# Conditioned transformer block with softmax attention and gated feed-forward, in batch groups

A Trainium2 kernel in raw Bass, and a series of changes to it. Each change is traced through the code, then its result is given.

The batch is cut into G groups of NB = 4 items, and each group runs normalisation, attention over 16 heads and a gated feed-forward with residuals. All five engines unroll one common schedule of beats T; `due` lists which group and piece of a stage falls on a beat, with BEATS = 8 beats between groups and a hand-ordered prologue for the first groups. Products land in named PSUM banks (`proj`, `pv`, `tok`, `ffn`) and the wider `score` and `raw`, which several stages share in turn; queries and keys are split into bf16 parts and stacked by DMA, and a transposed row maximum enters the scores through extra rows. Every hand-over is a semaphore count: an engine waits until the readers of a buffer have raised the count that frees it.

## The inputs

The reference program's inputs, by name, type and shape:

~~~text
x: float32 [32, 128, 128]
cond_256: float32 [32, 32]
L0_cond_Wq: float32 [128, 128]
L0_cond_Wk: float32 [128, 128]
L0_cond_Wv: float32 [128, 128]
L0_cond_Wo: float32 [128, 128]
L0_cond_g1w: float32 [128, 32]
L0_cond_g1b: float32 [128]
L0_cond_b1w: float32 [128, 32]
L0_cond_b1b: float32 [128]
L0_cond_g2w: float32 [128, 32]
L0_cond_g2b: float32 [128]
L0_cond_b2w: float32 [128, 32]
L0_cond_b2b: float32 [128]
L0_cond_gate_w: float32 [512, 128]
L0_cond_hid_w: float32 [512, 128]
L0_cond_out_w: float32 [128, 512]
~~~

## The kernel

This version passes the check below. Parts that the changes do not touch are left out, as marked.

~~~python
from contextlib import ExitStack
import concourse.bass as bass
from concourse import mybir
ALU = mybir.AluOpType
ACT = mybir.ActivationFunctionType
AX = mybir.AxisListType
F32 = mybir.dt.float32
F32R = mybir.dt.float32r
BF16 = mybir.dt.bfloat16
EPS = 1e-6
def bass_cond_transformer_block(
    nc: bass.Bass,
    x: bass.AP,
    cond: bass.AP,
    mod_w: bass.AP,
    mod_b: bass.AP,
    attn_w: bass.AP,
    ffn_in_w: bass.AP,
    ffn_out_w: bass.AP,
    out: bass.AP,
):
    L, B, D = x.shape
    DT = cond.shape[0]
    H = 16
    DH = D // H
    HC = ffn_out_w.shape[1]
    NB = 4
    G = B // NB
    W = NB * L
    HALVES = 2
    HH = H // HALVES
    HQ = 4
    BEATS = 2 * NB
    BW = HALVES * HQ * L
    WIN = 2
    PB = NB // WIN
    PW = PB * L
    PIECES = WIN * HC
    VW = 32
    VROW = HH * VW + DH
    DEN = HALVES * DH
    PARTS = 3
    Q_PART = [0, 0, 0, 1, 1, 2]
    K_PART = [0, 1, 2, 0, 1, 0]
    NBUF = 3
    VBUF = 2
    PBUF = 3
    MB = NB // 2
    MROWS = H * MB
    HALF_ROWS = 64
    RAW_ROWS = 62
    SHIFT = RAW_ROWS
    STK = 16 * 2 * len(Q_PART)
    SCALE = float(DH) ** -0.5
    assert D == 128 and L == 128 and W == 512 and B % (2 * NB) == 0 and H * DH == D and HC == 4
    MEAN, INV1, SCALE1, XT1, HI1 = -30, -28, -26, -23, -15
    VALUE, KEY, QUERY = -7, -14, -13
    STACK = -12
    RAW, MAXT = -7, -3
    PV = 1
    OT, TR2, NORM, TRO, WO, X1, INV2, XT2, HI2, RESID = 2, 2, 2, 3, 3, 4, 5, 6, 7, 6
    FFN, OUT, FINAL, WSTEP = 10, 15, 17, HC + 1
    LAST = BEATS * (G - 1) + FINAL + WSTEP
    SPREAD = BEATS * G + RAW + 1 - FFN
    ctx = ExitStack()
    with ctx:
        def sb(name, shape, dt=F32):
            return ctx.enter_context(nc.sbuf_tensor(name, shape, dt))
        def bank(name, width=512):
            return ctx.enter_context(nc.psum_tensor(name, [128, width], F32))
        def sem(name):
            return ctx.enter_context(nc.semaphore(name))
        cond_s = sb("cond_s", [DT, B])
        mod_w_s = sb("mod_w_s", [DT, 4, D])
        mod_b_s = sb("mod_b_s", [D, 4])
        attn_w_s = sb("attn_w_s", [D, 4, D])
        ffn_in_s = sb("ffn_in_s", [D, 2, HC * 128])
        ffn_out_s = sb("ffn_out_s", [128, HC, D])
        qk_hi = sb("qk_hi", [D, 2, D], F32R)
        qk_lo = sb("qk_lo", [D, 2, D], F32R)
        ffn_hi = sb("ffn_hi", [D, 2, HC * 128], F32R)
        ffn_lo = sb("ffn_lo", [D, 2, HC * 128], F32R)
        mod = sb("mod", [D, 4, B])
        ident = sb("ident", [128, 128])
        mhalf = sb("mhalf", [128, NB])
        zero = sb("zero", [128, 1])
        ones = sb("ones", [H * NB, L], BF16)
        x_s = sb("x_s", [L, B * D])
        sqx = sb("sqx", [L, NB, D])
        sq1 = sb("sq1", [L, NB])
        ms1 = sb("ms1", [L, NB])
        inv1 = sb("inv1", [L, NB])
        xs1 = sb("xs1", [L, 2, NB, D])
        xn1 = sb("xn1", [D, 3, NB, L])
        xn1_hi = sb("xn1_hi", [D, W], F32R)
        xn1_lo = sb("xn1_lo", [D, W], F32R)
        qp = sb("qp", [D, 2, PARTS, W], BF16)
        kp = sb("kp", [D, 2, PARTS, W], BF16)
# ... lines 99 to 126 left out
        ffn = bank("ffn")
        proj = bank("proj")
        s_x = [sem("s_xin0"), sem("s_xin1")]
        s_xrest = sem("s_xrest")
# ... lines 131 to 140 left out
        s_zeroq, s_zerok = [sem(f"s_zeroq{u}") for u in range(NBUF)], [sem(f"s_zerok{u}") for u in range(NBUF)]
        s_modp, s_mod, s_whi, s_wlo = sem("s_modp"), sem("s_mod"), sem("s_whi"), sem("s_wlo")
        s_sq1 = sem("s_sq1")
        s_ms1, s_inv1, s_xs1, s_xt1, s_xn1, s_hi1, s_lo1 = (sem("s_ms1"), sem("s_inv1"), sem("s_xs1"), sem("s_xt1"),
                                                            sem("s_xn1"), sem("s_hi1"), sem("s_lo1"))
        s_v, s_va = sem("s_v"), sem("s_va")
        s_q, s_qhi, s_qrest, s_qmid, s_qlo = sem("s_q"), sem("s_qhi"), sem("s_qrest"), sem("s_qmid"), sem("s_qlo")
        s_k, s_khi, s_krest, s_kmid, s_klo = sem("s_k"), sem("s_khi"), sem("s_krest"), sem("s_kmid"), sem("s_klo")
        s_raw, s_max, s_maxT, s_shi, s_slo = sem("s_raw"), sem("s_max"), sem("s_maxT"), sem("s_shi"), sem("s_slo")
        s_score, s_exp, s_pv, s_ot, s_tr2, s_rden = (sem("s_score"), sem("s_exp"), sem("s_pv"), sem("s_ot"),
                                                     sem("s_tr2"), sem("s_rden"))
        s_o, s_oTp, s_oT, s_wo, s_x1 = sem("s_o"), sem("s_oTp"), sem("s_oT"), sem("s_wo"), sem("s_x1")
        s_ms2, s_inv2, s_xs2, s_xt2, s_xn2, s_hi2, s_lo2 = (sem("s_ms2"), sem("s_inv2"), sem("s_xs2"), sem("s_xt2"),
                                                            sem("s_xn2"), sem("s_hi2"), sem("s_lo2"))
        s_up, s_tanh, s_gated, s_h, s_y, s_resid, s_fin = (sem("s_up"), sem("s_tanh"), sem("s_gated"), sem("s_h"),
                                                           sem("s_y"), sem("s_resid"), sem("s_fin"))
        def buf(g):
            return g % NBUF
        def stacked(g):
            return STK * (g // NBUF + 1)
        def shifted(g):
            return 32 * (g // NBUF + 1)
        def vbuf(g):
            return g % VBUF
        def tile_rows(e, n):
            return slice(HALF_ROWS * e, HALF_ROWS * e + n)
        def batch_cols(t):
            return slice((t // 2) * L, (t // 2) * L + L)
        def pair_cols(e, j):
            return slice((e * HQ + j) * L, (e * HQ + j + 1) * L)
        def due(T, first, n=1, every=1, since=0, floor=None):
            out = []
            for g in range(since, G):
                for i in range(n):
                    at = BEATS * g + first + every * i
                    if T == (at if floor is None else max(at, floor)):
                        out.append((g, i))
            return out
        def early(g):
            return g == 2
        def xt1_dst(g, b):
            if g < 2:
                return (score[:, 0:L], score[:, 512:512 + L], raw[:, 0:L], raw[:, 512:512 + L])[b]
            return (tok, ffn)[b % 2][:, 0:L] if early(g) else score[:, (b % 2) * 512:(b % 2) * 512 + L]
        def raw_dst(g, t):
            return score if g == 0 and t % 2 and t < BEATS - 1 else raw
        def key_dst(g):
            return pv if g == 1 else proj
        def query_dst(g):
            return (ffn, tok, proj)[min(g, 2)]
        def ffn_dst(n):
            return ffn[:] if n < SPREAD else (raw[:, 0:512], raw[:, 512:1024], ffn[:])[(n - SPREAD) % 3]
        def out_dst(g, w):
            return score[:, 0:512] if g == G - 1 and w == WIN - 1 else proj[:]
        def scores_in(T):
            return T if 0 <= T < BEATS * G else None
        def window_cols(g, w):
            return bass.ds(g * W + w * PB * D, PB * D)
        block = ctx.enter_context(nc.Block())
        @block.sync
        def _(sp):
            def stack_rows(g, dst, parts, part_of, part, ready):
                sp.wait_ge(ready, g + 1)
                for r in range(len(part_of)):
                    if part_of[r] == part:
                        sp.dma_start(dst[buf(g)][r::DH, :, :].rearrange("p h w -> p (h w)"),
                                     parts[:, g % 2, part, :]).then_inc(s_stack[buf(g)], 16)
            def shift_rows(g, half):
                for b in range(MB):
                    for i, ready in enumerate((s_shi, s_slo)):
                        sp.wait_ge(ready, 2 * g + half + 1)
                        sp.dma_start(qs[buf(g)][SHIFT + i::HALF_ROWS, :, (MB * half + b) * L:(MB * half + b + 1) * L],
                                     shift[H * b:H * (b + 1), half, i, :]).then_inc(
                                         s_shiftrow[buf(g)][MB * half + b], 16)
            def store(g, w):
                sp.wait_ge(s_fin, WIN * g + w + 1)
                sp.dma_start(out.rearrange("l b d -> l (b d)")[:, window_cols(g, w)],
                             x_s[:, window_cols(g, w)]).then_inc(s_out, 16)
            def stack(g):
                if g >= NBUF:
                    sp.wait_ge(s_score, BEATS * (g - NBUF + 1))
                else:
                    sp.wait_ge(s_zeroq[g], 1)
# ... lines 224 to 250 left out
            for T in range(LAST + 1):
                for g, w in due(T, FINAL, WIN, WSTEP):
                    store(g, w)
                for g, half in due(T, MAXT, 2, HQ):
                    shift_rows(g, half)
                for g, _ in due(T, STACK, since=2):
                    stack(g)
            sp.wait_ge(s_out, 16 * WIN * G)
        @block.tensor
        def _(pe):
            def split_product(dst, w_hi, w_lo, v_hi, v_lo):
                pe.matmul(dst, w_hi, v_hi, start=True, stop=False)
                pe.matmul(dst, w_hi, v_lo, start=False, stop=False)
                return pe.matmul(dst, w_lo, v_hi, start=False, stop=True)
            def a_transpose(g, b, T=None):
                pe.wait_ge(s_xs1, g + 1)
                if T is not None:
                    if scores_in(T) is not None:
                        pe.wait_ge(s_exp, T + 1)
                elif g == 1:
                    pe.wait_ge(s_xn1, b + 1)
                elif early(g):
                    pe.wait_ge(s_xn1, NB * g + max(b - 1, 0))
                    pe.wait_ge(s_qrest, 2)
                pe.transpose(xt1_dst(g, b), xs1[:, g % 2, b, :], ident[:]).then_inc(s_xt1, 1)
            def a_values(g):
                pe.wait_ge(s_xn1, NB * (g + 1))
                if g == 0:
                    pe.wait_ge(s_attnw, 16)
                    pe.wait_ge(s_krest, 1)
                elif g == 1:
                    pe.wait_ge(s_va, 1)
                else:
                    pe.wait_ge(s_qrest, g + 1)
                if g >= 3:
                    pe.wait_ge(s_fin, WIN * (g - 3) + 1)
                for b in range(NB):
                    mm = pe.matmul(proj[:, b * L:(b + 1) * L], xn1[:, g % 3, b, :], attn_w_s[:, 2, :],
                                   start=True, stop=True)
                mm.then_inc(s_v, 1)
            def a_key(g):
                pe.wait_ge(s_lo1, 2 * (g + 1))
                if g == 0:
                    pe.wait_ge(s_wlo, 1)
                elif g > 1:
                    pe.wait_ge(s_va, g)
                split_product(key_dst(g)[:], qk_hi[:, 1, :], qk_lo[:, 1, :], xn1_hi[:], xn1_lo[:]).then_inc(s_k, 1)
            def a_query(g):
                if g == 1:
                    pe.wait_ge(s_mod, 4)
                elif g > 1:
                    pe.wait_ge(s_krest, g + 1)
                split_product(query_dst(g)[:], qk_hi[:, 0, :], qk_lo[:, 0, :], xn1_hi[:], xn1_lo[:]).then_inc(s_q, 1)
            def b_raw(g, t):
                if t == 0:
                    pe.wait_ge(s_stack[buf(g)], stacked(g))
                if g == 0:
                    if t == 0:
                        pe.wait_ge(s_xn1, 2 * NB)
                    if t == BEATS - 1:
                        pe.wait_ge(s_max, t)
                    elif t >= 2:
                        pe.wait_ge(s_max, t - 1)
                else:
                    pe.wait_ge(s_max, BEATS * g + t)
                for j in range(HQ):
                    for e in range(HALVES):
                        h8 = HQ * (t % 2) + j
                        mm = pe.matmul(raw_dst(g, t)[:, pair_cols(e, j)],
                                       qs[buf(g)][tile_rows(e, RAW_ROWS), h8, batch_cols(t)],
                                       ks[buf(g)][tile_rows(e, RAW_ROWS), h8, batch_cols(t)], start=True, stop=True)
                mm.then_inc(s_raw, 1)
            def b_maxT(g, half):
                pe.wait_ge(s_max, BEATS * g + HQ * (half + 1))
                if g == 0 and half == 0:
                    pe.wait_ge(s_nmax0, 2)
                    pe.wait_ge(s_krest, 2)
                pe.transpose(pv[:, 3 * L:4 * L], nmax[g % 2][:, half * 128:half * 128 + 128],
                             ident[:]).then_inc(s_maxT, 1)
            def c_score(g, t):
                if t % 2 == 0:
                    pe.wait_ge(s_shiftrow[buf(g)][t // 2], shifted(g))
                if t == 0 and g < NBUF:
                    pe.wait_ge(s_onerows[g], 32)
                if g == 0 and t == 0:
                    pe.wait_ge(s_max, BEATS - 2)
                for f, b in due(BEATS * g + t - 1, XT1, NB, 2, since=3):
                    pe.wait_ge(s_xn1, NB * f + b + 1)
                if BEATS * g + t > 0:
                    pe.wait_ge(s_exp, BEATS * g + t)
                for j in range(HQ):
                    for e in range(HALVES):
                        h8 = HQ * (t % 2) + j
                        mm = pe.matmul(score[:, pair_cols(e, j)],
                                       ks[buf(g)][tile_rows(e, HALF_ROWS), h8, batch_cols(t)],
                                       qs[buf(g)][tile_rows(e, HALF_ROWS), h8, batch_cols(t)], start=True, stop=True)
                mm.then_inc(s_score, 1)
            def c_pv(g, t, T):
                if t == 0:
                    pe.wait_ge(s_va, g + 1)
                pe.wait_ge(s_exp, BEATS * g + t + 1)
                for f, i in due(T - 1, XT2, NB, 2):
                    pe.wait_ge(s_xn2, NB * f + i + 1)
                for f, half in due(T - 1, MAXT, 2, HQ):
                    pe.wait_ge(s_slo, 2 * f + half + 1)
                for e in range(HALVES):
                    for j in range(HQ):
                        at = e * HH * VW + (HQ * (t % 2) + j) * VW
                        mm = pe.matmul(pv[VW * j:VW * j + VW, (t % 2) * L:(t % 2 + 1) * L],
                                       va[vbuf(g)][:, t // 2, at:at + VW], p_s[:, (BEATS * g + t) % PBUF, pair_cols(e, j)],
                                       start=(e == 0), stop=(e == HALVES - 1))
                mm.then_inc(s_pv, 1)
            def c_tr2(g, i):
                pe.wait_ge(s_ot, NB * g + i + 1)
                if NB * g + i > 0:
                    pe.wait_ge(s_x1, NB * g + i)
                for r in range(2):
                    mm = pe.transpose(tok[:, r * L:(r + 1) * L], ot_s[:, i % 2, r * L:(r + 1) * L], ident[:])
                mm.then_inc(s_tr2, 1)
            def c_tro(g, i):
                pe.wait_ge(s_o, NB * g + i + 1)
                pe.transpose(tok[:, 2 * L:3 * L], o_s[:], ident[:]).then_inc(s_oTp, 1)
            def c_wo(g, i):
                pe.wait_ge(s_oT, NB * g + i + 1)
                pe.matmul(tok[:, 3 * L:4 * L], oT_s[:], attn_w_s[:, 3, :], start=True, stop=True).then_inc(s_wo, 1)
            def d_xt2(g, i, T):
                pe.wait_ge(s_xs2, NB * g + i + 1)
                if g == G - 1 and i > 0:
                    pe.wait_ge(s_xn2, NB * g + i)
                for f, n in due(T, OT, NB, 2):
                    pe.wait_ge(s_ot, NB * f + n + 1)
                pe.transpose(pv[:, 2 * L:3 * L], xs2[:, i, :], ident[:]).then_inc(s_xt2, 1)
            def d_gate_up(g, p):
                w, ch = divmod(p, HC)
                if g == 0 and p == 0:
                    pe.wait_ge(s_wlo, 2)
                if ch == 0:
                    pe.wait_ge(s_lo2, NB * g + PB * (w + 1))
                n = PIECES * g + p
                if 0 < n < SPREAD:
                    pe.wait_ge(s_h, n)
                elif SPREAD <= n < SPREAD + 2:
                    pe.wait_ge(s_max, BEATS * G)
                elif n >= SPREAD + 2:
                    pe.wait_ge(s_h, n - 2)
                cs = slice(ch * 128, ch * 128 + 128)
                hi, lo = (x[:, PB * w:PB * (w + 1), :].rearrange("d b l -> d (b l)") for x in (xn2_hi, xn2_lo))
                split_product(ffn_dst(n)[:, 0:PW], ffn_hi[:, 0, cs], ffn_lo[:, 0, cs], hi, lo)
                split_product(ffn_dst(n)[:, PW:2 * PW], ffn_hi[:, 1, cs], ffn_lo[:, 1, cs], hi, lo).then_inc(s_up, 1)
            def d_out(g, w, half):
                if g == 0 and w == 0 and half == 0:
                    pe.wait_ge(s_ffnout, 16)
                if half == 0:
                    pe.wait_ge(s_qrest, min(g + 4 + w, G))
                    pe.wait_ge(s_va, min(g + 3 + w, G))
                    if g == G - 1 and w == WIN - 1:
                        pe.wait_ge(s_exp, BEATS * G)
                    elif g + w > 0:
                        pe.wait_ge(s_fin, WIN * g + w)
                pe.wait_ge(s_h, PIECES * g + HC * w + 2 * half + 2)
                for ch in (2 * half, 2 * half + 1):
                    for b in range(PB):
                        mm = pe.matmul(out_dst(g, w)[:, b * D:(b + 1) * D], hT[:, HC * w + ch, b * L:(b + 1) * L],
                                       ffn_out_s[:, ch, :], start=(ch == 0 and b == 0), stop=(ch == HC - 1),
                                       skip_group_check=True)
                mm.then_inc(s_y, 1)
            pe.wait_ge(s_modw, 32)
            for i in range(4):
                mm = pe.matmul(tok[:, i * B:(i + 1) * B], mod_w_s[:, i, :], cond_s[:], start=True, stop=True)
            mm.then_inc(s_modp, 1)
            pe.wait_ge(s_mod, 4)
            pe.wait_ge(s_ident, 1)
            for b in range(NB):
                a_transpose(0, b)
            a_key(0)
            a_query(0)
            for b in range(NB):
                a_transpose(1, b)
            a_key(1)
            a_query(1)
            b_raw(0, 0)
            b_raw(0, 1)
            b_raw(0, 2)
            b_raw(0, 3)
            b_raw(0, 4)
            b_maxT(0, 0)
            b_raw(0, 5)
            a_transpose(2, 0)
            a_transpose(2, 1)
            a_values(0)
            a_transpose(2, 2)
            b_raw(0, 6)
            a_transpose(2, 3)
            for T in range(LAST + 1):
                for g, t in due(T, 0, BEATS):
                    c_score(g, t)
                for g, t in due(T, RAW, BEATS):
                    b_raw(g, t)
                for g, t in due(T, PV, BEATS):
                    c_pv(g, t, T)
                for g, i in due(T, TRO, NB, 2):
                    c_tro(g, i)
                for g, p in due(T, FFN, PIECES):
                    d_gate_up(g, p)
                for g, half in due(T, MAXT, 2, HQ):
                    b_maxT(g, half)
                for g, b in due(T, XT1, NB, 2, since=3):
                    a_transpose(g, b, T)
                for w in range(WIN):
                    for g, half in due(T, OUT + WSTEP * w, 2):
                        d_out(g, w, half)
                for g, i in due(T, WO, NB, 2):
                    c_wo(g, i)
                for g, i in due(T, XT2, NB, 2):
                    d_xt2(g, i, T)
                for g, i in due(T, TR2, NB, 2):
                    c_tr2(g, i)
                for g, _ in due(T, VALUE, since=1):
                    a_values(g)
                for g, _ in due(T, KEY, since=2):
                    a_key(g)
                for g, _ in due(T, QUERY, since=2):
                    a_query(g)
        @block.scalar
        def _(act):
            def a_mean(g):
                act.wait_ge(s_xrest, 16)
                act.wait_ge(s_inv1, g)
                for b in range(NB):
                    act.activation(sqx[:, b, :], x_s[:, bass.ds(g * W + b * D, D)], ACT.Square, scale=float(D) ** -0.5,
                                   accum_out=sq1[:, b:b + 1]).then_inc(s_sq1, 1)
            def a_norm(g, b):
                act.wait_ge(s_xt1, NB * g + b + 1)
                if b == 0 and g >= 3:
                    act.wait_ge(s_v, g - 2)
                    act.wait_ge(s_lo1, 2 * (g - 2))
                act.activation(xn1[:, g % 3, b, :], xt1_dst(g, b), ACT.Identity,
                               scale=mod[:, 0, bass.ds(g * NB + b, 1)],
                               bias=mod[:, 1, bass.ds(g * NB + b, 1)]).then_inc(s_xn1, 1)
            def a_values(g):
                act.wait_ge(s_v, g + 1)
                if g < VBUF:
                    act.wait_ge(s_va0[g], 3)
                else:
                    act.wait_ge(s_pv, BEATS * (g - VBUF + 1))
                heads = va[vbuf(g)][:].rearrange("l b (e q) -> l (b e) q", e=HALVES)[:, :, 0:HH * VW]
                act.activation(heads.rearrange("l n (h v) -> l n h v", v=VW)[:, :, :, 0:DH],
                               proj[:].rearrange("l (n h d) -> l n h d", h=HH, d=DH), ACT.Copy).then_inc(s_va, 1)
            def a_high(g, ready, src, dst, done):
                act.wait_ge(ready, g + 1)
                if g > 1:
                    act.wait_ge(s_stack[buf(g - 2)], stacked(g - 2))
                act.activation(dst[:, g % 2, 0, :], src[:], ACT.Copy).then_inc(done, 1)
            def a_middle(g, ready, rest, dst, done):
                act.wait_ge(ready, g + 1)
                act.activation(dst[:, g % 2, 1, :], rest[:], ACT.Copy).then_inc(done, 1)
            def c_exp(g, t):
                n = BEATS * g + t
                act.wait_ge(s_score, n + 1)
                if n >= PBUF:
                    act.wait_ge(s_pv, n - PBUF + 1)
                act.activation(p_s[:, n % PBUF, :], score[:], ACT.Exp, scale=SCALE).then_inc(s_exp, 1)
            def c_ot(g, i):
                act.wait_ge(s_pv, BEATS * g + 2 * i + 2)
                if NB * g + i >= 2:
                    act.wait_ge(s_tr2, NB * g + i - 1)
                act.activation(ot_s[:, i % 2, :], pv[:, 0:2 * L], ACT.Copy).then_inc(s_ot, 1)
            def c_oT(g, i):
                act.wait_ge(s_oTp, NB * g + i + 1)
                if NB * g + i > 0:
                    act.wait_ge(s_wo, NB * g + i)
                act.activation(oT_s[:], tok[:, 2 * L:3 * L], ACT.Copy).then_inc(s_oT, 1)
            def d_norm(g, i):
                act.wait_ge(s_xt2, NB * g + i + 1)
                if g > 0:
                    act.wait_ge(s_lo2, NB * (g - 1) + i + 1)
                act.activation(xn2[:, i, :], pv[:, 2 * L:3 * L], ACT.Identity,
                               scale=mod[:, 2, bass.ds(g * NB + i, 1)],
                               bias=mod[:, 3, bass.ds(g * NB + i, 1)]).then_inc(s_xn2, 1)
            def d_tanh(g, p):
                n = PIECES * g + p
                if n == 0:
                    act.wait_ge(s_table, 1)
                act.wait_ge(s_up, n + 1)
                if n >= 2:
                    act.wait_ge(s_gated, n - 1)
                act.activation(th[:, p % 2, :], ffn_dst(n)[:, 0:PW], ACT.Tanh, scale=0.5).then_inc(s_tanh, 1)
            def zero_fill(dst, done):
                act.activation(dst, zero[:].to_broadcast([128, dst.shape[1]]), ACT.Copy).then_inc(done, 1)
            def stack_high_queries():
                act.wait_ge(s_qhi, 1)
                act.wait_ge(s_zeroq[0], 1)
                for r in range(len(Q_PART)):
                    if Q_PART[r] == 0:
                        act.dma_start(qs[0][r::DH, :, :].rearrange("p h w -> p (h w)"),
                                      qp[:, 0, 0, :]).then_inc(s_stack[0], 16)
# ... lines 547 to 558 left out
            for b in range(NB):
                a_norm(0, b)
            a_high(0, s_k, key_dst(0), kp, s_khi)
            a_middle(0, s_krest, k_rest, kp, s_kmid)
            a_high(0, s_q, query_dst(0), qp, s_qhi)
            a_norm(1, 0)
# ... lines 565 to 568 left out
            a_norm(1, 3)
            a_high(1, s_k, key_dst(1), kp, s_khi)
            a_high(1, s_q, query_dst(1), qp, s_qhi)
            a_middle(1, s_krest, k_rest, kp, s_kmid)
            a_middle(1, s_qrest, q_rest, qp, s_qmid)
            a_mean(2)
# ... lines 575 to 581 left out
            for T in range(LAST + 1):
                for g, _ in due(T, KEY + 1, since=2):
                    a_high(g, s_k, key_dst(g), kp, s_khi)
                for g, _ in due(T, QUERY + 1, since=2):
                    a_high(g, s_q, query_dst(g), qp, s_qhi)
                for g, t in due(T, 0, BEATS):
                    c_exp(g, t)
                for g, i in due(T, OT, NB, 2):
                    c_ot(g, i)
                for g, _ in due(T, KEY + 1, since=2):
                    a_middle(g, s_krest, k_rest, kp, s_kmid)
                for g, i in due(T, TRO, NB, 2):
                    c_oT(g, i)
                for g, p in due(T, FFN, PIECES):
                    d_tanh(g, p)
                for g, _ in due(T, MEAN, since=4):
                    a_mean(g)
                for g, i in due(T, XT2, NB, 2):
                    d_norm(g, i)
                for g, b in due(T, XT1, NB, 2, since=3):
# ... lines 602 to 607 left out
        def _(dve):
            def a_mean(g):
                dve.wait_ge(s_x[g], 16)
                dve.wait_ge(s_inv1, g)
                for b in range(NB):
                    xb = x_s[:, bass.ds(g * W + b * D, D)]
                    dve.scalar_tensor_tensor(out=sqx[:, b, :], in0=xb, scalar=1.0 / D, in1=xb,
                                             op0=ALU.mult, op1=ALU.mult, accum_out=sq1[:, b:b + 1]).then_inc(s_sq1, 1)
            def a_hi(g, n):
                dve.wait_ge(s_xn1, NB * g + 2 * n + 2)
                if n == 0 and g > 0:
                    dve.wait_ge(s_q, g)
                    dve.wait_ge(s_lo1, 2 * g)
                dve.tensor_copy(xn1_hi[:, 2 * n * L:2 * (n + 1) * L],
                                xn1[:, g % 3, 2 * n:2 * n + 2, :].rearrange("d b l -> d (b l)")).then_inc(s_hi1, 1)
            def a_rest(g, src, parts, rest, high, lowest, done):
                dve.wait_ge(high, g + 1)
                if g > 0:
                    dve.wait_ge(lowest, g)
                dve.tensor_tensor(rest[:], src[:], parts[:, g % 2, 0, :], ALU.subtract).then_inc(done, 1)
            def lowest_first(rest, parts, mid, done):
                dve.wait_ge(mid, 1)
                dve.tensor_tensor(parts[:, 0, 2, :], rest[:], parts[:, 0, 1, :], ALU.subtract).then_inc(done, 1)
            def scale_first(g):
                dve.wait_ge(s_inv1, g + 1)
                dve.tensor_tensor(xs1[:, g], x_s[:, g * W:(g + 1) * W].rearrange("l (b d) -> l b d", b=NB),
                                  inv1[:].unsqueeze(2).to_broadcast([L, NB, D]), ALU.mult).then_inc(s_xs1, 1)
            def lo_first(n):
                dve.wait_ge(s_hi1, n + 1)
                at = slice(2 * n * L, 2 * (n + 1) * L)
                dve.tensor_tensor(xn1_lo[:, at], xn1[:, 0, 2 * n:2 * n + 2, :].rearrange("d b l -> d (b l)"),
                                  xn1_hi[:, at].bitcast(F32), ALU.subtract).then_inc(s_lo1, 1)
            def b_max(g, t):
                dve.wait_ge(s_raw, BEATS * g + t + 1)
                if t == 0:
                    if g == 0:
                        dve.wait_ge(s_nmax0, 2)
                    if g >= 2:
                        dve.wait_ge(s_maxT, 2 * (g - 1))
                at = 128 * (t // HQ) + H * (t // 2 % MB)
                heads = nmax[g % 2][:, at:at + H].rearrange("l (e q j) -> l e q j", e=HALVES, q=2)
                dve.tensor_reduce(heads[:, :, t % 2, :],
                                  raw_dst(g, t)[:].rearrange("l (e j m) -> l e j m", e=HALVES, j=HQ),
                                  AX.X, ALU.max, negate=True).then_inc(s_max, 1)
            def b_shift(g, half):
                dve.wait_ge(s_maxT, 2 * g + half + 1)
                if g > 0:
                    for b in range(MB):
                        dve.wait_ge(s_shiftrow[buf(g - 1)][MB * half + b], shifted(g - 1))
                dve.tensor_copy(shift[:, half, 0, :], pv[0:MROWS, 3 * L:4 * L]).then_inc(s_shi, 1)
                dve.wait_ge(s_shi, 2 * g + half + 1)
                dve.tensor_tensor(shift[:, half, 1, :], pv[0:MROWS, 3 * L:4 * L], shift[:, half, 0, :],
                                  ALU.subtract).then_inc(s_slo, 1)
# ... lines 661 to 673 left out
            def c_x1(g, i):
                n = NB * g + i
                dve.wait_ge(s_wo, n + 1)
                if g > 0:
                    dve.wait_ge(s_xs2, n - NB + 1)
                    if i == 0:
                        dve.wait_ge(s_resid, WIN * g)
                dve.tensor_tensor(x1[:, i, :], tok[:, 3 * L:4 * L], x_s[:, bass.ds(g * W + i * D, D)],
                                  ALU.add).then_inc(s_x1, 1)
                dve.wait_ge(s_x1, n + 1)
                dve.tensor_tensor_reduce(sqx1[:, i, :], x1[:, i, :], x1[:, i, :], 1.0 / D, EPS, ALU.mult, ALU.add,
                                         ms2[:, i:i + 1]).then_inc(s_ms2, 1)
            def d_hi(g, i):
                dve.wait_ge(s_xn2, NB * g + i + 1)
                if g > 0:
                    dve.wait_ge(s_up, PIECES * (g - 1) + HC * (i // PB + 1))
                    dve.wait_ge(s_lo2, NB * (g - 1) + i + 1)
                dve.tensor_copy(xn2_hi[:, i, :], xn2[:, i, :]).then_inc(s_hi2, 1)
            def d_hidden(g, p):
# ... lines 693 to 700 left out
                if g > 0:
                    dve.wait_ge(s_y, 2 * WIN * (g - 1) + 2 * w + ch // 2 + 1)
                dve.scalar_tensor_tensor(out=hT[:, p, :], in0=gated[:], scalar=0.5, in1=ffn_dst(n)[:, PW:2 * PW],
                                         op0=ALU.mult, op1=ALU.mult).then_inc(s_h, 1)
            def d_final(g, w):
                dve.wait_ge(s_y, 2 * WIN * g + 2 * w + 2)
                dve.wait_ge(s_resid, WIN * g + w + 1)
                dve.tensor_tensor(x_s[:, window_cols(g, w)], out_dst(g, w)[:, 0:PB * D],
                                  resid[:, g % 2, PB * w:PB * (w + 1), :].rearrange("l b d -> l (b d)"),
                                  ALU.add).then_inc(s_fin, 1)
            def zero_queries(u):
                dve.memset(qs[u][:].bitcast(F32), 0.0).then_inc(s_zeroq[u], 1)
            def zero_values(u):
                dve.memset(va[u][:], 0.0).then_inc(s_va0[u], 1)
# ... lines 715 to 719 left out
            dve.wait_ge(s_attnw, 16)
            dve.tensor_copy(qk_hi[:], attn_w_s[:, 0:2, :]).then_inc(s_whi, 1)
            for n in range(2):
                a_hi(0, n)
# ... lines 724 to 764 left out
        def _(pool):
            def a_inv(g):
                pool.wait_ge(s_sq1, NB * (g + 1))
                pool.tensor_scalar(ms1[:], sq1[:], EPS, None, ALU.add).then_inc(s_ms1, 1)
                pool.wait_ge(s_ms1, g + 1)
                if g > 0:
                    pool.wait_ge(s_xs1, g)
                pool.tensor_tensor(inv1[:], ms1[:], mhalf[:], ALU.pow).then_inc(s_inv1, 1)
            def a_scale(g):
                pool.wait_ge(s_inv1, g + 1)
                if g > 1:
                    pool.wait_ge(s_xt1, NB * (g - 1))
                pool.tensor_tensor(xs1[:, g % 2], x_s[:, bass.ds(g * W, W)].rearrange("l (b d) -> l b d", b=NB),
                                   inv1[:].unsqueeze(2).to_broadcast([L, NB, D]), ALU.mult).then_inc(s_xs1, 1)
            def a_lo(g, n):
                pool.wait_ge(s_hi1, 2 * g + n + 1)
                if n == 0 and g > 0:
                    pool.wait_ge(s_q, g)
                at = slice(2 * n * L, 2 * (n + 1) * L)
                pool.tensor_tensor(xn1_lo[:, at], xn1[:, g % 3, 2 * n:2 * n + 2, :].rearrange("d b l -> d (b l)"),
                                   xn1_hi[:, at].bitcast(F32), ALU.subtract).then_inc(s_lo1, 1)
            def a_lowest(g, rest, parts, mid, done):
                pool.wait_ge(mid, g + 1)
                if g > 1:
                    pool.wait_ge(s_stack[buf(g - 2)], stacked(g - 2))
                pool.tensor_tensor(parts[:, g % 2, 2, :], rest[:], parts[:, g % 2, 1, :],
                                   ALU.subtract).then_inc(done, 1)
            def d_inv(g, i):
                n = NB * g + i
                pool.wait_ge(s_ms2, n + 1)
                if n > 0:
                    pool.wait_ge(s_xs2, n)
                pool.tensor_tensor(inv2[:, i:i + 1], ms2[:, i:i + 1], mhalf[:, 0:1], ALU.pow).then_inc(s_inv2, 1)
            def d_scale(g, i):
                pool.wait_ge(s_inv2, NB * g + i + 1)
                if g > 0:
                    pool.wait_ge(s_xt2, NB * (g - 1) + i + 1)
                pool.tensor_tensor(xs2[:, i, :], x1[:, i, :], inv2[:, i:i + 1].to_broadcast([L, D]),
                                   ALU.mult).then_inc(s_xs2, 1)
            def d_lo(g, i):
                pool.wait_ge(s_hi2, NB * g + i + 1)
                if g > 0:
                    pool.wait_ge(s_up, PIECES * (g - 1) + HC * (i // PB + 1))
                pool.tensor_tensor(xn2_lo[:, i, :], xn2[:, i, :], xn2_hi[:, i, :].bitcast(F32),
                                   ALU.subtract).then_inc(s_lo2, 1)
            def d_resid(g, w):
                pool.wait_ge(s_x1, NB * g + PB * (w + 1))
                if g > 1:
                    pool.wait_ge(s_fin, WIN * (g - 2) + w + 1)
                pool.tensor_tensor(resid[:, g % 2, PB * w:PB * (w + 1), :], x1[:, PB * w:PB * (w + 1), :],
                                   x_s[:, window_cols(g, w)].rearrange("l (b d) -> l b d", b=PB),
                                   ALU.add).then_inc(s_resid, 1)
            def zero_keys(u):
                pool.memset(ks[u][:].bitcast(F32), 0.0).then_inc(s_zerok[u], 1)
            def zero_queries(u):
                pool.memset(qs[u][:].bitcast(F32), 0.0).then_inc(s_zeroq[u], 1)
            def surround_values(u):
                pool.wait_ge(s_va0[u], 1)
                for e in range(HALVES):
                    heads = va[u][:, :, e * HH * VW:(e + 1) * HH * VW].rearrange("l b (h v) -> l b h v", v=VW)
                    pool.memset(heads[:, :, :, DEN + e:DEN + e + 1], 1.0).then_inc(s_va0[u], 1)
# ... lines 826 to 838 left out
            pool.wait_ge(s_whi, 1)
            pool.tensor_tensor(qk_lo[:], attn_w_s[:, 0:2, :], qk_hi[:].bitcast(F32), ALU.subtract).then_inc(s_wlo, 1)
            a_lowest(0, k_rest, kp, s_kmid, s_klo)
            a_lo(1, 0)
# ... lines 843 to 853 left out
            for T in range(LAST + 1):
# ... lines 855 to 868 left out
                if T == HQ + 1:
                    pool.wait_ge(s_whi, 2)
                    pool.tensor_tensor(ffn_lo[:], ffn_in_s[:], ffn_hi[:].bitcast(F32), ALU.subtract).then_inc(s_wlo, 1)
                for g, _ in due(T, INV1, since=4):
                    a_inv(g)
                for g, _ in due(T, SCALE1, since=4):
                    a_scale(g)
def kernel(x, cond_256, L0_cond_Wq, L0_cond_Wk, L0_cond_Wv, L0_cond_Wo, L0_cond_g1w, L0_cond_g1b, L0_cond_b1w,
# ... lines 877 to 884 left out
    def half_dim_head(w):
        return w.reshape(2, heads // 2, dim // heads, dim).transpose(0, 2, 1, 3).reshape(dim, dim)
    def pair_rows(w):
        return w.reshape(2, 2, heads // 4, dim // heads, dim).transpose(1, 2, 0, 3, 4).reshape(dim, dim)
# ... lines 889 to 900 left out
    aps = [nc.dram_tensor(n, a.shape, mybir.dt.from_np(a.dtype), kind="ExternalInput").ap() for n, a in arrays.items()]
    batch, length, _ = x.shape
    out = nc.dram_tensor("out_y", (length, batch, dim), F32, kind="ExternalOutput").ap()
# ... lines 904 to 907 left out
~~~

## The check

Each version is built for the chip and then run in the instruction-level simulator with its race detector on. The run must end, and the outputs must be finite and agree with the reference within bounds. A version can fail by a data race (a PSUM bank conflict among them), a semaphore race, a deadlock, NaN or inf, wrong values, a read of memory that it has not written, or a refusal by the build. The simulator fills memory that was never written with NaN and refuses most reads of bytes that still belong to an earlier tile.

## Change 1, to the kernel above

~~~diff
--- before.py
+++ after.py
@@ -57,9 +57,9 @@
     VALUE, KEY, QUERY = -7, -14, -13
     STACK = -12
     RAW, MAXT = -7, -3
-    PV = 1
+    PV = 2
     OT, TR2, NORM, TRO, WO, X1, INV2, XT2, HI2, RESID = 2, 2, 2, 3, 3, 4, 5, 6, 7, 6
-    FFN, OUT, FINAL, WSTEP = 10, 15, 17, HC + 1
+    FFN, OUT, FINAL, WSTEP = 10, 15, 16, HC + 2
     LAST = BEATS * (G - 1) + FINAL + WSTEP
     SPREAD = BEATS * G + RAW + 1 - FFN
     ctx = ExitStack()
@@ -349,7 +349,7 @@
                 if t == 0:
                     pe.wait_ge(s_va, g + 1)
                 pe.wait_ge(s_exp, BEATS * g + t + 1)
-                for f, i in due(T - 1, XT2, NB, 2):
+                for f, i in due(T - 2, XT2, NB, 2):
                     pe.wait_ge(s_xn2, NB * f + i + 1)
                 for f, half in due(T - 1, MAXT, 2, HQ):
                     pe.wait_ge(s_slo, 2 * f + half + 1)
@@ -414,6 +414,9 @@
                                        ffn_out_s[:, ch, :], start=(ch == 0 and b == 0), stop=(ch == HC - 1),
                                        skip_group_check=True)
                 mm.then_inc(s_y, 1)
+            def unread_products(n):
+                for _ in range(n):
+                    pe.matmul(proj[:, 0:2 * D], qk_hi[:, 1, :], qk_hi[:].rearrange("d n e -> d (n e)"), start=True, stop=True)
             pe.wait_ge(s_modw, 32)
             for i in range(4):
                 mm = pe.matmul(tok[:, i * B:(i + 1) * B], mod_w_s[:, i, :], cond_s[:], start=True, stop=True)
@@ -430,8 +433,11 @@
             a_query(1)
             b_raw(0, 0)
             b_raw(0, 1)
+            unread_products(4)
             b_raw(0, 2)
+            unread_products(4)
             b_raw(0, 3)
+            unread_products(4)
             b_raw(0, 4)
             b_maxT(0, 0)
             b_raw(0, 5)
@@ -446,19 +452,23 @@
                     c_score(g, t)
                 for g, t in due(T, RAW, BEATS):
                     b_raw(g, t)
-                for g, t in due(T, PV, BEATS):
-                    c_pv(g, t, T)
+                for g, i in due(T, PV, NB, 2):
+                    c_pv(g, 2 * i, T)
+                    c_pv(g, 2 * i + 1, T)
                 for g, i in due(T, TRO, NB, 2):
                     c_tro(g, i)
                 for g, p in due(T, FFN, PIECES):
                     d_gate_up(g, p)
                 for g, half in due(T, MAXT, 2, HQ):
+                    for f, i in due(T - 1, XT2, NB, 2):
+                        pe.wait_ge(s_xn2, NB * f + i + 1)
                     b_maxT(g, half)
                 for g, b in due(T, XT1, NB, 2, since=3):
                     a_transpose(g, b, T)
                 for w in range(WIN):
-                    for g, half in due(T, OUT + WSTEP * w, 2):
-                        d_out(g, w, half)
+                    for g, _ in due(T, OUT + WSTEP * w):
+                        d_out(g, w, 0)
+                        d_out(g, w, 1)
                 for g, i in due(T, WO, NB, 2):
                     c_wo(g, i)
                 for g, i in due(T, XT2, NB, 2):
~~~

The change issues c_pv in pairs at PV = 2, moves its s_xn2 wait, adds one before b_maxT, joins the d_out halves, shifts FINAL and WSTEP, and places unread_products between early b_raw calls. Two things are to be checked: whether every read of proj completes before unread_products or d_out overwrites it, and whether d_norm, c_ot and b_shift finish reading pv before each later tensor write to that bank.

Until `a_values(0)` the only product in `proj` that has a reader is `a_key(0)`'s, read by `a_high` and then, behind `s_khi`, by `a_rest`, which raises `s_krest`. `b_raw(0, 0)` waits for `s_xn1` at 8, and `a_norm(1, 3)` stands on the scalar queue behind `a_middle(0, s_krest, ...)`. Both reads are therefore over before the twelve products. `d_out(g, w, 0)` stands at beats 8g + 15 and 8g + 21 and waits for `s_qrest` at g + 4 + w and `s_va` at g + 3 + w, both capped at G, and for `s_fin` at 2g + w. Those are the query, value and output products last put into `proj`; the final window goes to `score`, behind `s_exp` at 8G instead of `s_fin`.

`c_pv` pairs and `d_xt2` stand at even beats, `b_maxT` at odd ones. A pair at T waits on `s_xn2` for the `d_xt2` at T - 2 and on `s_slo` for a `b_maxT` at T - 1. `b_maxT` waits on `s_xn2` for T - 1. `d_xt2` and `c_tr2` at T wait on `s_ot` for that beat's `c_ot`. After the last pair, at 8G, `d_xt2(G - 1, i)` waits on `s_xn2` itself. `b_shift(0, 0)` is covered by `s_shiftrow` in `c_score(0, 0)`, so each reader of `pv` is awaited.

Verdict: it passes the check.

Result: the version passed the check.

## Change 2, to the kernel above

This one passes the check and is taken as given; some later changes start from it.

~~~diff
--- before.py
+++ after.py
@@ -414,6 +414,9 @@
                                        ffn_out_s[:, ch, :], start=(ch == 0 and b == 0), stop=(ch == HC - 1),
                                        skip_group_check=True)
                 mm.then_inc(s_y, 1)
+            def unread_products(n):
+                for _ in range(n):
+                    pe.matmul(proj[:, 0:2 * D], qk_hi[:, 1, :], qk_hi[:].rearrange("d n e -> d (n e)"), start=True, stop=True)
             pe.wait_ge(s_modw, 32)
             for i in range(4):
                 mm = pe.matmul(tok[:, i * B:(i + 1) * B], mod_w_s[:, i, :], cond_s[:], start=True, stop=True)
~~~

## Change 3, on top of change 2

~~~diff
--- before.py
+++ after.py
@@ -433,8 +433,11 @@
             a_query(1)
             b_raw(0, 0)
             b_raw(0, 1)
+            unread_products(4)
             b_raw(0, 2)
+            unread_products(4)
             b_raw(0, 3)
+            unread_products(4)
             b_raw(0, 4)
             b_maxT(0, 0)
             b_raw(0, 5)
@@ -449,8 +452,9 @@
                     c_score(g, t)
                 for g, t in due(T, RAW, BEATS):
                     b_raw(g, t)
-                for g, t in due(T, PV, BEATS):
-                    c_pv(g, t, T)
+                for g, i in due(T, PV, NB, 2):
+                    c_pv(g, 2 * i, T)
+                    c_pv(g, 2 * i + 1, T)
                 for g, i in due(T, TRO, NB, 2):
                     c_tro(g, i)
                 for g, p in due(T, FFN, PIECES):
~~~

The change calls unread_products(4) three times among the early b_raw calls and issues c_pv in pairs every second beat from PV = 1. Two things are to be checked: whether b_shift has finished reading pv, as s_slo reports, before the next tensor write to that bank after b_maxT, and whether the first key product in proj has been fully read before unread_products overwrites it.

`c_pv` pairs now stand at beats 8g + 1 + 2i, all odd. Inside them `due(T - 1, MAXT, 2, HQ)` looks at an even beat, while `b_maxT` stands at 8g - 3 and 8g + 1, so no pair waits on `s_slo`. At beat 1 `c_pv(0, 0)` and `c_pv(0, 1)` bring `s_pv` to 2, then `b_maxT(0, 1)` is issued and `b_shift(0, 1)` reads `pv[0:MROWS, 3 * L:4 * L]` twice.

`c_ot(0, 0)` waits for `s_pv` at 2 and stands behind `c_exp(0, 2)`, which follows `c_score(0, 2)`. That score waits on `s_shiftrow[0][1]`, a row of half 0, which needs `s_slo` at 1 and not 2. The scalar read of `pv[:, 0:2 * L]` and the vector subtract are thus unordered, in one bank on partitions 0 to 31.

In `proj`, `b_raw(0, 0)` waits for `s_xn1` at 8, and `a_norm(1, 3)` follows `a_middle(0, s_krest, ...)`, so the key product has been read. The fault is in `pv`: the Trainium skill's PSUM page counts two reads by different engines as a collision that returns wrong data.

Verdict: it fails with a data race.

Result: the version failed with a data race.

~~~text
PsumBankConflict: PSUM bank conflict (core 0): Activation READ(pv) and the earlier DVE READ(pv) both use PSUM bank 4, partitions 0-31, and nothing orders them: the earlier instruction is DVE instruction #38 and engine Activation is only synchronized with DVE instructions through #35. Two engines may not access one 2048-byte PSUM bank within the same 32-partition quadrant at the same time, reads included and whether or not their bytes overlap (here partitions 0-31 on DVE and 0-127 on Activation): the bank is one single-ported RAM per partition and the hardware does not arbitrate. On trn2 the NEFF runs to completion and NRT reports TRAINIUM_NC_ERROR_TYPE_PSUM_COLLISION (NRT_EXEC_COMPLETED_WITH_ERR, code 1004), a colliding read can return corrupted data and a colliding Activation or DVE write is mostly dropped; measured for every pairing of a PE write, an Activation read or write and a DVE read or write in one block, clean across quadrants and across banks. Order the two with a semaphore wait, or put them on different banks. (neuron-cc's scheduler fences such pairs, in a pass concourse does not run; Tile serializes the accesses to each PSUM bank.)
[cut]
~~~

## Change 4, on top of change 2

~~~diff
--- before.py
+++ after.py
@@ -429,12 +429,17 @@
             a_query(0)
             for b in range(NB):
                 a_transpose(1, b)
+            pe.wait_ge(s_krest, 1)
+            unread_products(24)
             a_key(1)
             a_query(1)
             b_raw(0, 0)
             b_raw(0, 1)
+            unread_products(4)
             b_raw(0, 2)
+            unread_products(4)
             b_raw(0, 3)
+            unread_products(4)
             b_raw(0, 4)
             b_maxT(0, 0)
             b_raw(0, 5)
~~~

The change adds a wait for s_krest and unread_products(24) before a_key(1), and three unread_products(4) calls among the early b_raw calls. Two things are to be checked: whether a_high and a_rest have both finished reading proj once s_krest reaches 1, and whether s_krest can reach 1 without tensor work that stands behind the new wait.

`a_key(0)` puts its product into `key_dst(0)`, which is `proj`, and raises `s_k`. `a_high` copies it and raises `s_khi`. `a_rest` waits on `dve.wait_ge(high, g + 1)`, subtracts from the same `src`, and raises `s_krest`. A count of 1 there follows both reads. The 24 products and the later three sets of four then write `proj[:, 0:2 * D]` with no reader left; `a_query(0)` went to `ffn`, `a_key(1)` goes to `pv`, `a_query(1)` to `tok`. `a_values(0)` rewrites all 512 columns afterwards on the same engine.

The tensor work that `s_krest` needs is the opening `mod_w_s` products, `a_transpose(0, b)` for `a_norm(0, b)` and `a_key(0)` for `a_high`; all stand before the wait. What stands behind it begins with `a_key(1)`, which waits for `s_lo1` at 4, hence `s_hi1` at 4 and `s_xn1` at 8. The eighth increment is `a_norm(1, 3)`, queued on the scalar engine after `a_middle(0, s_krest, ...)`. `a_key(1)` could never start before `s_krest` reached 1, so the wait is met.

Verdict: it passes the check.

Result: the version passed the check.

## Change 5, on top of change 4

~~~diff
--- before.py
+++ after.py
@@ -429,8 +429,6 @@
             a_query(0)
             for b in range(NB):
                 a_transpose(1, b)
-            pe.wait_ge(s_krest, 1)
-            unread_products(24)
             a_key(1)
             a_query(1)
             b_raw(0, 0)
~~~

The change removes the wait for s_krest and unread_products(24) before a_key(1), leaving the three unread_products(4) calls among the b_raw calls. Two things are to be checked: whether the s_stack wait in b_raw(0, 0) implies that the first key product in proj has been fully read before those calls, and whether their writes to proj are ordered before a_values(0) and its reader.

`b_raw(0, 0)` waits for `s_stack[0]` at `stacked(0)`, which is 16 * 2 * 6 = 192, the total of twelve row copies of 16 each. `K_PART` names part 1 twice, and that part of `kp` is written by `a_middle(0, s_krest, k_rest, kp, s_kmid)` behind `s_krest` at 1. The same `b_raw` also waits for `s_xn1` at 8, and `a_norm(1, 3)` stands behind that `a_middle` on the scalar queue. `s_krest` is raised by `a_rest`, which waits for `s_khi` from `a_high`. Both readers of the key product in `proj` are done before the first set of four.

The three sets stand before `b_raw(0, 4)`, and `a_values(0)` comes after `b_raw(0, 5)` on the same engine. Matmuls start and complete in program order, as the Trainium skill's TensorE page states. `a_values(0)` writes columns 0 to 511 with `start=True` and puts `s_v` on its last matmul, so all twelve products are finished when the scalar `a_values(0)` passes `act.wait_ge(s_v, g + 1)` and reads `proj`.

Verdict: it passes the check.

Result: the version passed the check.

## Change 6, on top of change 1

~~~diff
--- before.py
+++ after.py
@@ -349,7 +349,7 @@
                 if t == 0:
                     pe.wait_ge(s_va, g + 1)
                 pe.wait_ge(s_exp, BEATS * g + t + 1)
-                for f, i in due(T - 2, XT2, NB, 2):
+                for f, i in due(T - 1, XT2, NB, 2):
                     pe.wait_ge(s_xn2, NB * f + i + 1)
                 for f, half in due(T - 1, MAXT, 2, HQ):
                     pe.wait_ge(s_slo, 2 * f + half + 1)
@@ -429,6 +429,8 @@
             a_query(0)
             for b in range(NB):
                 a_transpose(1, b)
+            pe.wait_ge(s_krest, 1)
+            unread_products(24)
             a_key(1)
             a_query(1)
             b_raw(0, 0)
~~~

The change makes c_pv look for d_xt2 at T - 1 instead of T - 2 for its s_xn2 wait, and adds a wait for s_krest and unread_products(24) before a_key(1). Two things are to be checked: whether d_norm has finished reading pv before each c_pv pair writes that bank, and whether the first key product in proj is fully read before unread_products overwrites it.

`c_pv` pairs and `d_xt2` stand at even beats, so `due(T - 1, XT2, NB, 2)` is empty and a pair awaits no `s_xn2` itself. Its order comes from beat T - 1. Each odd beat from 3 to 8G + 1 holds a `c_wo`, waiting on `s_oT` for the `c_oT` of that same beat. On the scalar engine this `c_oT` follows the `d_norm` of beat T - 2, and that queue is strict FIFO by the Trainium skill's PSUM page. The last pair stands at beat 8G, inside that range, so every pair finds the read of `pv` finished. A `b_maxT` comes before the `c_wo` of its beat and has its own `s_xn2` wait.

`proj` holds `a_key(0)`'s product. `a_high` reads it and raises `s_khi`; `a_rest` waits for that, reads and raises `s_krest`. At 1 both reads are over. The count needs no tensor work from behind the wait: `a_key(1)` itself needs `s_xn1` at 8, and `a_norm(1, 3)` stands behind `a_middle(0, s_krest, ...)`.

Verdict: it passes the check.

Result: the version passed the check.

## Change 7, on top of change 1

~~~diff
--- before.py
+++ after.py
@@ -429,6 +429,8 @@
             a_query(0)
             for b in range(NB):
                 a_transpose(1, b)
+            pe.wait_ge(s_krest, 1)
+            unread_products(24)
             a_key(1)
             a_query(1)
             b_raw(0, 0)
@@ -460,8 +462,6 @@
                 for g, p in due(T, FFN, PIECES):
                     d_gate_up(g, p)
                 for g, half in due(T, MAXT, 2, HQ):
-                    for f, i in due(T - 1, XT2, NB, 2):
-                        pe.wait_ge(s_xn2, NB * f + i + 1)
                     b_maxT(g, half)
                 for g, b in due(T, XT1, NB, 2, since=3):
                     a_transpose(g, b, T)
~~~

The change adds a wait for s_krest and unread_products(24) before a_key(1), and removes the s_xn2 wait ahead of b_maxT. Two things are to be checked: whether s_krest at 1 means that proj has no reader left when unread_products writes it, and whether d_norm has finished reading pv from the preceding beat's d_xt2 before b_maxT writes that bank.

`proj` is `key_dst(0)`. `a_high` reads it and raises `s_khi`; `a_rest` waits for that count, reads it and raises `s_krest`. At 1 no reader is left, so the 24 products are safe.

In `pv`, `d_xt2(0, 1)` stands at beat 8 and raises `s_xt2` to 2; `d_norm(0, 1)` then reads `pv[:, 2 * L:3 * L]`. `b_maxT(1, 1)` stands at beat 9 and writes `pv[:, 3 * L:4 * L]`, the same bank, behind only `s_max` at 16, a count raised by `b_max`, which in groups 0 and 1 waits on `s_raw` and, once, `s_nmax0`. The scalar counts awaited between the two are `s_ot` at 4 in `c_tr2(0, 3)` and `s_exp` at 9 in `c_score(1, 1)`. `c_ot` and `c_exp` of beat 8 both stand ahead of that beat's `d_norm`, so neither count covers it. Pairs of `c_pv` stand at even beats, so beat 9 has none; the pair at beat 8 looks back to beat 6, and `c_wo(0, 3)` with its `s_oT` wait comes after it. The transpose can write the bank while `d_norm(0, 1)` is still reading.

Verdict: it fails with a data race.

Result: the version failed with a data race.

~~~text
PsumBankConflict: PSUM bank conflict (core 0): PE WRITE(pv) and the earlier Activation READ(pv) both use PSUM bank 4, partitions 0-31, and nothing orders them: the earlier instruction is Activation instruction #72 and engine PE is only synchronized with Activation instructions through #71. Two engines may not access one 2048-byte PSUM bank within the same 32-partition quadrant at the same time, reads included and whether or not their bytes overlap (here partitions 0-127 on Activation and 0-127 on PE): the bank is one single-ported RAM per partition and the hardware does not arbitrate. On trn2 the NEFF runs to completion and NRT reports TRAINIUM_NC_ERROR_TYPE_PSUM_COLLISION (NRT_EXEC_COMPLETED_WITH_ERR, code 1004), a colliding read can return corrupted data and a colliding Activation or DVE write is mostly dropped; measured for every pairing of a PE write, an Activation read or write and a DVE read or write in one block, clean across quadrants and across banks. Order the two with a semaphore wait, or put them on different banks. (neuron-cc's scheduler fences such pairs, in a pass concourse does not run; Tile serializes the accesses to each PSUM bank.)
[cut]
~~~

## Change 8, to the kernel above

~~~diff
--- before.py
+++ after.py
@@ -333,7 +333,7 @@
                 if t == 0 and g < NBUF:
                     pe.wait_ge(s_onerows[g], 32)
                 if g == 0 and t == 0:
-                    pe.wait_ge(s_max, BEATS - 2)
+                    pe.wait_ge(s_max, HQ)
                 for f, b in due(BEATS * g + t - 1, XT1, NB, 2, since=3):
                     pe.wait_ge(s_xn1, NB * f + b + 1)
                 if BEATS * g + t > 0:
@@ -349,7 +349,7 @@
                 if t == 0:
                     pe.wait_ge(s_va, g + 1)
                 pe.wait_ge(s_exp, BEATS * g + t + 1)
-                for f, i in due(T - 1, XT2, NB, 2):
+                for f, i in due(T - 2, XT2, NB, 2):
                     pe.wait_ge(s_xn2, NB * f + i + 1)
                 for f, half in due(T - 1, MAXT, 2, HQ):
                     pe.wait_ge(s_slo, 2 * f + half + 1)
~~~

The change lowers the s_max count that c_score(0, 0) awaits from BEATS - 2 to HQ, and makes c_pv look for d_xt2 at T - 2 instead of T - 1 for its s_xn2 wait. Two things are to be checked: whether b_max(0, 5) has read score before c_score(0, 0) overwrites it, and whether d_norm has finished reading pv before the next c_pv writes that bank.

`raw_dst(0, t)` returns `score` for t = 1, 3 and 5. `b_raw(0, 5)` fills it, and `b_max(0, 5)` reads all of it and raises `s_max` to 6. Before beat 0 the last tensor wait on that semaphore is in `b_raw(0, 6)`, `pe.wait_ge(s_max, t - 1)`, a count of 5, which stands for `b_max(0, 4)`. `c_score(0, 0)` then waits for `s_max` at HQ = 4, already passed. Its `s_shiftrow[0][0]` wait leads back to `b_shift(0, 0)` and `b_maxT(0, 0)`, which asked for 4 as well. No count of 6 stands in front of the write.

The first matmul into `score[:, pair_cols(e, j)]` can therefore start while the vector engine is still reducing that bank over the same partitions.

In `pv` there is a second fault. `d_xt2(0, 0)` stands at beat 6, and `c_pv(0, 6)` at beat 7 now looks at beat 5, where there is none, so it writes without an `s_xn2` wait. Beat 0 is reached before beat 7, so the conflict on `score` is met first.

Verdict: it fails with a data race.

Result: the version failed with a data race.

~~~text
PsumBankConflict: PSUM bank conflict (core 0): PE WRITE(score) and the earlier DVE READ(score) both use PSUM bank 0, partitions 0-31, and nothing orders them: the earlier instruction is DVE instruction #33 and engine PE is only synchronized with DVE instructions through #32. Two engines may not access one 2048-byte PSUM bank within the same 32-partition quadrant at the same time, reads included and whether or not their bytes overlap (here partitions 0-127 on DVE and 0-127 on PE): the bank is one single-ported RAM per partition and the hardware does not arbitrate. On trn2 the NEFF runs to completion and NRT reports TRAINIUM_NC_ERROR_TYPE_PSUM_COLLISION (NRT_EXEC_COMPLETED_WITH_ERR, code 1004), a colliding read can return corrupted data and a colliding Activation or DVE write is mostly dropped; measured for every pairing of a PE write, an Activation read or write and a DVE read or write in one block, clean across quadrants and across banks. Order the two with a semaphore wait, or put them on different banks. (neuron-cc's scheduler fences such pairs, in a pass concourse does not run; Tile serializes the accesses to each PSUM bank.)
[cut]
~~~
